# A change to a kernel

A Trainium2 kernel in raw Bass. Each change is traced through the code before it is run; then its result is given, and at the end why.

## The inputs

From the reference program:

~~~python
kernel_name = 'mk_vit_tower_d1_tok_img512_r4_bfeb8d'
~~~

The reference program's inputs, by name, type and shape:

~~~text
x: float32 [64, 1, 128, 128]
L0_tok_W1_w: float32 [128, 256]
L0_tok_W1_b: float32 [128]
L0_tok_W1_sw: float32 [128, 256]
L0_tok_W1_sb: float32 [128]
L0_tok_W2_w: float32 [128, 256]
L0_tok_W2_b: float32 [128]
L0_tok_W2_sw: float32 [128, 256]
L0_tok_W2_sb: float32 [128]
L0_tok_W3_w: float32 [128, 128]
L0_tok_W3_b: float32 [128]
L0_tok_eps_in1: float32 [256]
L0_tok_eps_out1: float32 [128]
L0_tok_eps_in2: float32 [256]
L0_tok_eps_out2: float32 [128]
L0_attn_W_qkv: float32 [128, 256]
L0_attn_W_proj: float32 [128, 128]
L0_attn_b_proj: float32 [128]
L0_ffn_expert_sel: float32 [32, 128]
L0_ffn_keys: float32 [32, 128, 128]
L0_ffn_values: float32 [32, 128, 128]
~~~

## The kernel

This version passes the check below. Parts that the changes do not touch are left out, as marked.

~~~python
from contextlib import ExitStack
import concourse.bass as bass
from concourse import mybir
F32 = mybir.dt.float32
BF16 = mybir.dt.bfloat16
I32 = mybir.dt.int32
U32 = mybir.dt.uint32
ALU = mybir.AluOpType
ACT = mybir.ActivationFunctionType
AX_X = mybir.AxisListType.X
P = 128
def vit_tower_kernel(nc, x_t, w_t, sw_t, w_cols, w3_t, bias_rows, w_qv, w_out, sel_t, keys, values,
                     pos, out):
    HALVES, _, T = x_t.shape
    SEQS, L, D = out.shape
    HID = w_t.shape[-1]
    HEADS, HD = 8, D // 8
    E = keys.shape[1]
    TILES = T // P
    GT = 4
    GROUPS = TILES // GT
    GTOK = GT * P
    GSEQ = GTOK // L
    GB = (3, 3, 2)
    BLOCKS = len(GB)
    BT = tuple(GT * n for n in GB)
    BTM = max(BT)
    LAST = tuple(sum(GB[:b + 1]) - 1 for b in range(BLOCKS))
    FIRST = tuple(GT * (LAST[b] + 1) - BT[b] for b in range(BLOCKS))
    assert LAST[-1] == GROUPS - 1
    SCH = tuple(-(-(2 * bt + E - 1) // GT) for bt in BT)
    CHUNKS = sum(SCH)
    KR = 4
    COMBINE_AT = 20
# ... lines 35 to 40 left out
    HP = 32
    VW = HD + 1
    VROW = 3 * 2 * VW + 64
    assert L == 64 and D == 128 and HID == 128 and HALVES == 2
    EPS = 1e-5
    V_BANK = (6,) * (BLOCKS - 2) + (2, 3)
    N_BANK = (5,) * (BLOCKS - 2) + (1, 5)
    ROW_BANK, HID_BANK, Y_BANK = 0, 4, 2
    def x2_at(g):
        return 0 if g == GROUPS - 1 else 1
    def bank_of(g):
        return 6 if g == GROUPS - 1 else 7
# ... lines 53 to 58 left out
    def block_of(t):
        return max(b for b in range(BLOCKS) if t >= FIRST[b])
    xg_dram = [nc.dram_tensor(f"xg_rows{b}", [SCH[b] * GTOK, D], F32, kind="Internal").ap()
               for b in range(BLOCKS)]
    y_dram = [nc.dram_tensor(f"y_rows{b}", [SCH[b] * GTOK, D], F32, kind="Internal").ap()
               for b in range(BLOCKS)]
    with ExitStack() as ctx:
        def sb(name, shape, dt=F32):
            return ctx.enter_context(nc.sbuf_tensor(name, shape, dt))
        def sem(name):
            return ctx.enter_context(nc.semaphore(name))
        banks = [ctx.enter_context(nc.psum_tensor(f"bank{i}", [P, 512], F32)) for i in range(8)]
# ... lines 71 to 74 left out
        ident = sb("ident", [P, P])
# ... lines 76 to 104 left out
        pos_u = sb("pos_u", [P, 2, TILES], U32)
        etab = sb("etab", [1, BLOCKS, P], I32)
        bmaxsq = sb("bmaxsq", [P, TILES])
        seqmax = sb("seqmax", [TILES // 2, 3, 2])
        seqmax_b = sb("seqmax_b", [TILES // 2, P])
        XS = 2 * T
        arena_a = sb("arena_a", [P, XS])
        xT = arena_a[:, :].rearrange("p (f t) -> p f t", f=2)
        bT = arena_a[:, 0:2 * 2 * GTOK].rearrange("p (u f t) -> p u f t", u=2, f=2)
        probs = arena_a[:, 2 * 2 * GTOK:2 * 2 * GTOK + 4 * GTOK].rearrange("p (r t f j) -> p r t f j", r=4, t=GT, f=2)
        arena_b = sb("arena_b", [P, 10 * 1024 + 512])
        mish = arena_b[:, 0:2 * 4 * GTOK].rearrange("p (u k t) -> p u k t", u=2, k=4)
        XR = 6
        o = 8 * GTOK
        xg = arena_a[:, o:o + XR * GTOK].rearrange("p (u t d) -> p u t d", u=XR, t=GT)
        o += XR * GTOK
        xgT = arena_a[:, o:o + 2 * GTOK].rearrange("p (u t) -> p u t", u=2)
        assert o + 2 * GTOK <= XS
        keyc = sb("keyc", [P, KR, GT, HID])
        hexT = sb("hexT", [P, 2, GTOK])
        yb = sb("yb", [P, 2, GT, D])
        o = 0
        def part(n):
            nonlocal o
            o += n
            return arena_b[:, o - n:o]
        xnT = part(2 * GTOK).rearrange("p (u t) -> p u t", u=2)
        sq = part(GTOK)
        aT = part(2 * 2 * GTOK).rearrange("p (u f t) -> p u f t", u=2, f=2)
        o_sb = part(2 * GTOK).rearrange("p (u t b j d) -> p u t b j d", u=2, t=GT, b=2, j=4)
        o = 2 * 6 * GTOK
        vbd = part(2 * GT * 2 * VROW).rearrange("p (u t b v) -> p u t b v", u=2, t=GT, b=2)
        x2T = part(2 * GTOK).rearrange("p (u t) -> p u t", u=2)
        oT = x2T
        a_tok = sb("a_tok", [P, 2, GT, HEADS, HP])
# ... lines 140 to 144 left out
        mv = sb("mv", [P, 2, GT, 2])
        veps = sb("veps", [P, 2, GT])
        rstd = sb("rstd", [P, 2, GT])
        all_mv = sb("all_mv", [P, TILES, 2])
        sel = sb("sel", [P, 2, GT, E])
        minus_w = sb("minus_w", [P, GT, 2])
        m8 = sb("m8", [P, GT, 8])
# ... lines 152 to 160 left out
        YR, OR = 8, 4
# ... lines 162 to 177 left out
        S = {n: sem(n) for n in names}
# ... lines 179 to 230 left out
        def _(pool):
# ... lines 232 to 246 left out
            pool.tensor_tensor(f_abs[:, :], f_abs[:, :], half[:, 0:6], ALU.pow).then_inc(S["s_powed"], 1)
            def ln1_rstd(n):
                pool.wait_ge(S["ln_eps"], n + 1)
                pool.tensor_tensor(rstd[:, n % 2], veps[:, n % 2], mhalf[:, :], ALU.pow).then_inc(S["ln_rstd"], 1)
            def add_bproj(n):
                pool.wait_ge(S["ln_xn"], GT * (n + 1))
                ts = slice(GT * n, GT * n + GT)
                pool.tensor_tensor(h[:, ts], h[:, ts], bias_b[:, 1].unsqueeze(1).to_broadcast([P, GT, D]), ALU.add)\
                    .then_inc(S["hb_done"], 1)
# ... lines 256 to 265 left out
                    pool.memset(vbd[r, u, :, b, 0:HEADS * VW].rearrange("p t (h v) -> p t h v", v=VW)[:, :, :, HD:VW],
                                1.0).then_inc(S["s_bg"], 1)
            pool.wait_ge(S["s_bg"], 5)
            for n in range(GROUPS):
                ln1_rstd(n)
                if n >= 1:
                    add_bproj(n - 1)
            add_bproj(GROUPS - 1)
            def scatter(b, t, k):
                pool.indirect_dma_start(
                    xg_dram[b], bass.IndirectOffsetOnAxis(ap=pos_u[:, k, t:t + 1], axis=0),
                    xn[:, t, :], None).then_inc(S[f"scat{b}"], 16)
# ... lines 278 to 287 left out
                    for t in range(at, at + BT[b] // 2):
                        for k in range(2):
                            scatter(b, t, k)
            for t in range(TILES):
                if t in FIRST:
                    n = sum(SCH[:block_of(t) + 1])
                    pool.wait_ge(S["y_st0"], 16 * -(-n // 2))
# ... lines 295 to 300 left out
        def _(act):
            def gate_in(n):
                u = n % 2
                act.wait_ge(S["lin_ps"], 2 * n + 1)
                if n >= 2:
                    act.wait_ge(S["m_gi"], n - 1)
                    act.wait_ge(S["m_min"], n - 1)
                act.activation(mish[:, u, 0], banks[2 + 2 * u][:, :], ACT.Identity, bias=bn_col[:, 0:1])\
                   .then_inc(S["m_gate"], 1)
            def gate_exp(n):
                u = n % 2
                act.wait_ge(S["m_min"], n + 1)
                act.activation(mish[:, u, 2], mish[:, u, 2], ACT.Exp).then_inc(S["m_exp"], 1)
            def gate_square(n):
                u = n % 2
                act.wait_ge(S["m_exp"], n + 1)
                act.activation(mish[:, u, 2], mish[:, u, 2], ACT.Square, bias=ones_f[:, 0:1]).then_inc(S["m_square"], 1)
            def gate_log(n):
                u = n % 2
                act.wait_ge(S["m_square"], n + 1)
                act.activation(mish[:, u, 2], mish[:, u, 2], ACT.Ln, bias=ones_f[:, 0:1]).then_inc(S["m_log"], 1)
            def gate_recip(n):
                u = n % 2
                act.wait_ge(S["m_log"], n + 1)
                act.activation(mish[:, u, 2], mish[:, u, 2], ACT.Exp, scale=-1.0).then_inc(S["m_rec"], 1)
            def ln1_apply(n):
                act.wait_ge(S["ln_shift"], n + 1)
                for t in range(GT):
                    act.activation(xn[:, GT * n + t], h[:, GT * n + t], ACT.Identity, bias=shift[:, n % 2, t:t + 1],
                                   scale=rstd[:, n % 2, t:t + 1]).then_inc(S["ln_xn"], 1)
# ... lines 331 to 334 left out
                act.activation(eo_diag[:, a], ident[:, :], ACT.Copy, scale=f_abs[:, a:a + 1]).then_inc(S["s_diag"], 1)
            act.wait_ge(S["s_ones"], 3)
            act.wait_ge(S["s_wn"], 5)
            for n in range(GROUPS + 1):
                if n < GROUPS:
                    gate_in(n)
                if n >= 1:
                    gate_log(n - 1)
                if n < GROUPS:
                    gate_exp(n)
                if n >= 1:
                    gate_recip(n - 1)
                if n < GROUPS:
                    gate_square(n)
                if n >= 3:
                    ln1_apply(n - 3)
            def e_xT(g):
                act.wait_ge(S["xT_in_psum"], g + 1)
                if g >= 2:
                    act.wait_ge(S["qv_in_psum"], GT * (g - 1))
                act.activation(xnT[:, g % 2], banks[0][:, :], ACT.Copy).then_inc(S["xT_copied"], 1)
            def qv_half(q):
                return banks[1 + q][:, :].rearrange("p (t a h d) -> p t a h d", t=2, a=2, h=HEADS)
            def e_sq(g, q):
                if g >= 1:
                    act.wait_ge(S["q_norms"], g)
                act.wait_ge(S["qv_in_psum"], GT * g + 2 * q + 2)
                act.activation(sq[:, 256 * q:256 * q + 256].rearrange("p (t x) -> p t x", t=2),
                               qv_half(q)[:, :, 0].rearrange("p t h d -> p t (h d)"), ACT.Square).then_inc(S["q_squared"], 1)
            def e_q(g, q):
                if g == 0 and q == 0:
                    act.wait_ge(S["tok_zero"], 3)
                if g >= 2:
                    act.wait_ge(S["aT_in_psum"], 2 * (g - 1))
                    act.wait_ge(S["b_rows_done"], 3 * (g - 1))
                act.activation(a_tok[:, g % 2, 2 * q:2 * q + 2, :, 0:HD], qv_half(q)[:, :, 0], ACT.Copy)\
                   .then_inc(S["q_copied"], 1)
            def e_v(g, q):
                if g == 0 and q == 0:
# ... lines 374 to 376 left out
                for b in range(2):
                    r = slice(L * b, L * b + L)
                    act.activation(
                        vbd[r, g % 2, 2 * q:2 * q + 2, b, 0:HEADS * VW]
                        .rearrange("p t (h v) -> p t h v", v=VW)[:, :, :, 0:HD],
                        qv_half(q)[r, :, 1], ACT.Copy).then_inc(S["v_copied"], 1)
            def e_a(g):
                u = g % 2
                act.wait_ge(S["norm_products"], g + 1)
                act.activation(c8[:, u, 1], c8[:, u, 0], ACT.Ln, bias=tiny[:, 0:1]).then_inc(S["root_first"], 1)
                act.wait_ge(S["root_first"], 2 * g + 1)
                act.activation(c8[:, u, 1], c8[:, u, 1], ACT.Exp, scale=0.5).then_inc(S["root_first"], 1)
# ... lines 389 to 394 left out
            def e_aT(g, f):
                act.wait_ge(S["aT_in_psum"], 2 * g + f + 1)
                if g >= 2:
                    act.wait_ge(S["scores_ready"], 2 * (g - 1))
                act.activation(aT[:, g % 2, f], banks[1 + f][:, :], ACT.Copy).then_inc(S["aT_copied"], 1)
            def e_bT(g):
                act.wait_ge(S["bT_in_psum"], 2 * g + 2)
                if g >= 2:
                    act.wait_ge(S["scores_ready"], 2 * (g - 1))
                act.activation(bT[:, g % 2, 1], banks[1][:, :], ACT.Copy).then_inc(S["bT_high_copied"], 1)
            def e_rstd2(g):
                act.wait_ge(S["ln2_eps"], g + 1)
                if g >= 2:
                    act.wait_ge(S["ln2_xn"], GT * (g - 1))
                act.activation(rstd[:, g % 2], veps[:, g % 2], ACT.Ln).then_inc(S["ln2_log"], 1)
                act.wait_ge(S["ln2_log"], g + 1)
                act.activation(rstd[:, g % 2], rstd[:, g % 2], ACT.Exp, scale=-0.5).then_inc(S["ln2_rstd"], 1)
            def e_oT(g):
                act.wait_ge(S["oT_in_psum"], g + 1)
                act.activation(oT[:, 0], banks[bank_of(g)][:, :], ACT.Copy).then_inc(S["oT_copied"], 1)
# ... lines 415 to 420 left out
                    act.wait_ge(S["sel_plus_one"], g)
                act.activation(sel[:, 0].rearrange("p t e -> p (t e)"), banks[bank_of(g)][:, 0:GT * E], ACT.Exp, scale=-1.0)\
                   .then_inc(S["sel_exp"], 1)
            act.wait_ge(S["m_u"], GROUPS - 1)
            e_xT(0)
            ln1_apply(GROUPS - 2)
            for q in range(2):
                e_sq(0, q)
            for q in range(2):
                e_q(0, q)
                e_v(0, q)
            e_a(0)
            ln1_apply(GROUPS - 1)
            e_aT(0, 0)
            e_aT(0, 1)
            e_bT(0)
            for g in range(GROUPS - 1):
                nxt, old = True, g >= 1
                if old:
                    e_oT(g - 1)
# ... lines 441 to 464 left out
                    e_sel(g - 1)
                if nxt:
                    e_bT(g + 1)
            def f_xT(n):
                act.wait_ge(S["rowsT_in_psum"], n + 1)
                if n >= 2:
                    act.wait_ge(S["hidden_ps"], n - 1)
# ... lines 472 to 488 left out
            G = GROUPS - 1
# ... lines 490 to 527 left out
        def _(dve):
# ... lines 529 to 563 left out
            def gate_min(n):
                u = n % 2
                dve.wait_ge(S["m_gate"], n + 1)
                if n >= 2:
                    dve.wait_ge(S["m_u"], n - 1)
                dve.tensor_scalar(mish[:, u, 2], mish[:, u, 0], 20.0, None, ALU.min).then_inc(S["m_min"], 1)
            def gate_inner(n):
                u = n % 2
                dve.wait_ge(S["lin_ps"], 2 * n + 2)
                if n == 0:
                    dve.wait_ge(S["s_wn"], 5)
                if n >= 2:
                    dve.wait_ge(S["m_u"], n - 1)
                dve.scalar_tensor_tensor(out=mish[:, u, 1], in0=banks[3 + 2 * u][:, :], scalar=bn_col[:, 1:2],
                                         in1=mish[:, u, 0], op0=ALU.add, op1=ALU.mult).then_inc(S["m_gi"], 1)
            def gate_out(n):
                u = n % 2
                dve.wait_ge(S["m_rec"], n + 1)
                dve.wait_ge(S["m_gi"], n + 1)
                if n >= 2:
                    dve.wait_ge(S["w3_ps"], n - 1)
                dve.scalar_tensor_tensor(out=mish[:, u, 3], in0=mish[:, u, 2], scalar=0.5, in1=mish[:, u, 1],
                                         op0=ALU.subtract, op1=ALU.mult).then_inc(S["m_u"], 1)
            def ln1_add(n):
                u = n % 2
                ts = slice(GT * n, GT * n + GT)
                if n == 0:
                    dve.wait_ge(S["s_wn"], 6)
                dve.wait_ge(S["w3_ps"], n + 1)
                dve.scalar_tensor_tensor(out=h[:, ts], in0=banks[6 + u][:, :].rearrange("p (t d) -> p t d", t=GT),
                                         scalar=-2.0, in1=base[:, :].unsqueeze(1).to_broadcast([P, GT, D]),
                                         op0=ALU.mult, op1=ALU.add).then_inc(S["h_done"], 1)
# ... lines 596 to 609 left out
            def ln1_shift(n):
                u = n % 2
                dve.wait_ge(S["ln_rstd"], n + 1)
                if n >= 2:
                    dve.wait_ge(S["ln_xn"], GT * (n - 1))
                dve.scalar_tensor_tensor(out=shift[:, u],
                                         in0=all_mv[:, GT * n:GT * n + GT, 0:1].rearrange("p t a -> p (t a)"),
                                         scalar=-1.0, in1=rstd[:, u], op0=ALU.mult, op1=ALU.mult)\
                   .then_inc(S["ln_shift"], 1)
            def seq_norms(i):
                v, ve, vr = (seqmax[:, k] for k in range(3))
                dve.wait_ge(S["n2_ps"], i + 1)
                dve.tensor_reduce(v, banks[(1, 7)[i]][0:TILES // 2, 0:P].rearrange("p (b l) -> p b l", b=2), AX_X, ALU.max)\
                   .then_inc(S["bm_s"], 1)
                dve.wait_ge(S["bm_s"], 4 * i + 1)
                dve.tensor_scalar(ve, v, EPS, None, ALU.add).then_inc(S["bm_s"], 1)
                dve.wait_ge(S["bm_s"], 4 * i + 2)
                dve.reciprocal(vr, ve).then_inc(S["bm_s"], 1)
                dve.wait_ge(S["bm_s"], 4 * i + 3)
                dve.scalar_tensor_tensor(out=seqmax_b[:, :].rearrange("p (b l) -> p b l", b=2),
                                         in0=v.unsqueeze(2).to_broadcast([TILES // 2, 2, L]), scalar=float(D),
                                         in1=vr.unsqueeze(2).to_broadcast([TILES // 2, 2, L]),
                                         op0=ALU.mult, op1=ALU.mult).then_inc(S["bm_s"], 1)
            def seq_norms_out(i):
                dve.wait_ge(S["bm_ps"], i + 1)
                dve.tensor_copy(bmaxsq[:, TILES // 2 * i:TILES // 2 * (i + 1)], banks[(1, 7)[i]][:, P:P + TILES // 2])\
                   .then_inc(S["bm_dve"], 1)
            def d_v(g):
                u = g % 2
                dve.wait_ge(S["q_squared"], 2 * g + 2)
# ... lines 640 to 645 left out
                    dve.wait_ge(S["aT_in_psum"], 2 * (g - 1))
                dve.tensor_copy(a_tok[:, u, :, :, HD:HD + 1].rearrange("p t h x -> p (t h) x"),
                                v8[:, u].unsqueeze(2)).then_inc(S["q_rows_done"], 1)
            for n in range(GROUPS + 2):
                if n < GROUPS:
                    gate_min(n)
                if 1 <= n <= GROUPS:
                    gate_inner(n - 1)
                if n >= 2:
                    ln1_add(n - 2)
                if n >= 3:
                    ln1_shift(n - 3)
                if 1 <= n <= GROUPS:
                    gate_out(n - 1)
                if n >= 2:
                    ln1_stats(n - 2)
                if n == GROUPS // 2 + 2:
                    seq_norms(0)
                if n == GROUPS // 2 + 3:
                    seq_norms_out(0)
            def d_cx(g):
                u = g % 2
                dve.wait_ge(S["seq_norm_ps"], g + 1)
                if g % (GROUPS // 2) == 0:
                    dve.wait_ge(S["bm_dve"], g // (GROUPS // 2) + 1)
                dve.tensor_tensor(c8[:, u, 0].rearrange("p (t h) -> p t h", t=GT),
                                  banks[0][:, 0:GT * HEADS].rearrange("p (t h) -> p t h", t=GT),
                                  bmaxsq[:, GT * g:GT * g + GT].unsqueeze(2).to_broadcast([P, GT, HEADS]),
                                  ALU.mult).then_inc(S["norm_products"], 1)
# ... lines 675 to 694 left out
            def d_bT(g):
                dve.wait_ge(S["bT_in_psum"], 2 * g + 1)
                if g >= 2:
                    dve.wait_ge(S["scores_ready"], 2 * (g - 1))
                dve.tensor_copy(bT[:, g % 2, 0], banks[0][:, :]).then_inc(S["bT_low_copied"], 1)
# ... lines 700 to 710 left out
            def d_ln2(g):
# ... lines 712 to 721 left out
                for t in range(GT):
                    dve.bn_aggr(mv[:, u, t, :], stats[:, t, :]).then_inc(S["ln2_mv"], 1)
                dve.wait_ge(S["ln2_mv"], GT * (g + 1))
                dve.tensor_scalar(veps[:, u], mv[:, u, :, 1:2].rearrange("p t a -> p (t a)"), EPS, None, ALU.add)\
                   .then_inc(S["ln2_eps"], 1)
            def d_ln2_apply(g):
                dve.wait_ge(S["ln2_rstd"], g + 1)
                for t in range(GT):
                    dve.tensor_scalar(xn[:, GT * g + t], h[:, GT * g + t], mv[:, g % 2, t, 0:1],
                                      rstd[:, g % 2, t:t + 1], ALU.subtract, ALU.mult).then_inc(S["ln2_xn"], 1)
            def d_top(g):
                dve.wait_ge(S["sel_exp"], g + 1)
                dve.tensor_scalar(sel[:, 1], sel[:, 0], -1.0, 1.0, ALU.mult, ALU.subtract).then_inc(S["sel_plus_one"], 1)
# ... lines 735 to 782 left out
            def key_copy(n):
# ... lines 784 to 790 left out
                    skip_runtime_bounds_check_because="1 to E of the E experts begin at or before a unit, and d_etab takes one off")
                for t, e in enumerate(experts):
                    dve.tensor_copy(keyc[:, n % KR, t:t + 1, :], keys_sb[:, bass.ds(e, 1), :]).then_inc(S["keys_copied"], 1)
            d_v(0)
            d_cx(0)
            ln1_shift(GROUPS - 1)
            d_cc(0)
            d_bT(0)
            for g in range(GROUPS - 1):
                nxt, old = True, g >= 1
                if g - 2 in LAST:
                    b = LAST.index(g - 2)
# ... lines 803 to 808 left out
                    d_ln2(g - 1)
                if nxt:
                    d_v(g + 1)
                if old:
                    d_ln2_apply(g - 1)
                if nxt:
                    d_cx(g + 1)
                d_o(g, 0)
                if nxt:
                    d_cc(g + 1)
                d_o(g, 1)
                if nxt:
                    d_bT(g + 1)
                if old:
                    d_top(g - 1)
                if g == 0:
                    seq_norms(1)
                    seq_norms_out(1)
            def combine(t):
                g = t // GT
                dve.wait_ge(S[f"gat{t % YR}"], 32 * (t // YR + 1))
# ... lines 830 to 836 left out
            G = GROUPS - 1
# ... lines 838 to 862 left out
        def _(pe):
            def linear(n):
                u = n % 2
                pe.wait_ge(S[f"ld_x{n}"], 16)
                for a in range(2):
                    if n >= 2:
                        pe.wait_ge(S["m_gate" if a == 0 else "m_gi"], n - 1)
                    for f in range(2):
                        mm = pe.matmul(banks[2 + 2 * u + a][:, :], wn_t[:, a, f, :],
                                       xT[:, f, GTOK * n:GTOK * n + GTOK], start=(f == 0), stop=(f == 1))
                    mm.then_inc(S["lin_ps"], 1)
            def embed(n):
                u = n % 2
                pe.wait_ge(S["m_u"], n + 1)
                if n >= 2:
                    pe.wait_ge(S["h_done"], n - 1)
                for t in range(GT):
                    mm = pe.matmul(banks[6 + u][:, D * t:D * t + D], mish[:, u, 3, P * t:P * t + P], w3T[:, :],
                                   start=True, stop=True)
                mm.then_inc(S["w3_ps"], 1)
# ... lines 883 to 895 left out
            def t_qv(g):
                pe.wait_ge(S["xT_copied"], g + 1)
                pe.wait_ge(S["ld_attn"], 16 * 4)
                if g >= 1:
                    pe.wait_ge(S["bT_high_copied"], g)
                    pe.wait_ge(S["aT_copied"], 2 * g)
                for t in range(GT):
                    pe.matmul(banks[1 + t // 2][:, 256 * (t % 2):256 * (t % 2) + 256], xnT[:, g % 2, P * t:P * t + P],
                              wqv[:, :], start=True, stop=True)\
                      .then_inc(S["qv_in_psum"], 1)
            def t_a2(g):
                pe.wait_ge(S["q_norms"], g + 1)
                pe.wait_ge(S["xT_copied"], g + 1)
                pe.matmul(banks[0][:, 0:GT * HEADS], seq_ones[:, :], v8[:, g % 2], start=True, stop=True)\
                  .then_inc(S["seq_norm_ps"], 1)
            def t_at(g, f):
                pe.wait_ge(S["q_rows_done"], g + 1)
                pe.wait_ge(S["q_copied"], 2 * (g + 1))
                pe.wait_ge(S["v_copied"], GT * g + 2 * f + 2)
                for t in range(GT):
                    mm = pe.transpose(banks[1 + f][:, P * t:P * t + P],
                                      a_tok[:, g % 2, t, 4 * f:4 * f + 4, :].rearrange("p h x -> p (h x)"),
                                      ident[:, :])
                mm.then_inc(S["aT_in_psum"], 1)
            def t_bt(g, f):
                pe.wait_ge(S["b_rows_done"], 3 * (g + 1))
                pe.wait_ge(S["aT_copied"], 2 * g + 1)
                for t in range(GT):
                    mm = pe.transpose(banks[f][:, P * t:P * t + P],
                                      b_tok[:, g % 2, t, 4 * f:4 * f + 4, :].rearrange("p h x -> p (h x)"),
                                      ident[:, :])
                mm.then_inc(S["bT_in_psum"], 1)
            def t_s(g, p):
                if p == 0:
                    pe.wait_ge(S["bT_low_copied"], g + 1)
                    pe.wait_ge(S["bT_high_copied"], g + 1)
                    pe.wait_ge(S["aT_copied"], 2 * (g + 1))
# ... lines 933 to 959 left out
                mm.then_inc(S["heads_in_psum"], 1)
            def t_ot(g):
                if g == 0:
                    pe.wait_ge(S["bm_dve"], 2)
                pe.wait_ge(S["heads_done"], 2 * (g + 1))
                if g == GROUPS - 1:
                    pe.wait_ge(S["probs_ready"], 4 * GROUPS)
# ... lines 967 to 1027 left out
                pe.matmul(n_ps[0:1, P:2 * P], ecol[:, 0:1], ident[:, :], start=True, stop=True)\
                  .then_inc(S["tile_expert_ps"], 1)
            def t_n2(i):
                pe.wait_ge(S["ln_mv"], TILES // 2 * (i + 1))
                pe.transpose(banks[(1, 7)[i]][0:TILES // 2, 0:P],
                             all_mv[:, TILES // 2 * i:TILES // 2 * (i + 1), 1:2].rearrange("p t a -> p (t a)"), ident[:, :])\
                  .then_inc(S["n2_ps"], 1)
            def t_bm(i):
                pe.wait_ge(S["bm_s"], 4 * (i + 1))
                pe.transpose(banks[(1, 7)[i]][:, P:P + TILES // 2], seqmax_b[:, :], ident[0:TILES // 2, 0:TILES // 2])\
                  .then_inc(S["bm_ps"], 1)
            for n in range(GROUPS + 2):
                if n < GROUPS:
                    linear(n)
                if n >= 2:
                    embed(n - 2)
                if n == GROUPS // 2 + 2:
                    t_n2(0)
                if n == GROUPS // 2 + 3:
                    t_bm(0)
                if n == GROUPS:
                    t_x(0)
            pe.wait_ge(S["m_gate"], GROUPS - 1)
            pe.wait_ge(S["bm_dve"], 1)
            t_qv(0)
            t_a2(0)
            t_at(0, 0)
            t_at(0, 1)
            t_bt(0, 0)
            t_bt(0, 1)
            for g in range(GROUPS - 1):
                nxt, old = True, g >= 1
                if old:
                    t_ot(g - 1)
# ... lines 1062 to 1064 left out
                    t_count(LAST.index(g - 2))
                    t_before(LAST.index(g - 2))
                t_s(g, 0)
                if g - 2 in LAST:
                    t_first(LAST.index(g - 2))
                    t_row(LAST.index(g - 2))
                if old:
                    t_y(g - 1)
                if nxt:
                    t_qv(g + 1)
                t_s(g, 1)
                if g == 0:
                    t_n2(1)
                t_o(g, 0)
                if nxt:
                    t_a2(g + 1)
                    t_at(g + 1, 0)
                if old:
                    t_x2(g - 1)
                t_o(g, 1)
                if nxt:
                    t_at(g + 1, 1)
                if old:
                    t_l(g - 1)
                if nxt:
                    t_bt(g + 1, 0)
                    t_bt(g + 1, 1)
                if g == 0:
                    t_bm(1)
            def f_tp(n):
                pe.wait_ge(S[f"xg_l{n % XR}"], 16 * (n // XR + 1))
                if n == 0:
# ... lines 1097 to 1131 left out
            G = GROUPS - 1
# ... lines 1133 to 1173 left out
def kernel(**inputs):
# ... lines 1175 to 1178 left out
    seqs, _, high, wide = a["x"].shape
# ... lines 1180 to 1211 left out
    args = [nc.dram_tensor(k, v.shape, mybir.dt.from_np(v.dtype), kind="ExternalInput").ap()
            for k, v in arrays.items()]
    args.append(nc.dram_tensor("tokens_out", (seqs, tokens, emb), F32, kind="ExternalOutput").ap())
# ... lines 1215 to 1218 left out
~~~

## The check

Each version is built for the chip and then run in the instruction-level simulator with its race detector on. The run must end, and the outputs must be finite and agree with the reference within bounds. A version can fail by a data race, a semaphore race, a deadlock, NaN or inf, wrong values, a read of memory that it has not written, or a refusal by the build. The simulator fills memory that was never written with NaN and refuses most reads of bytes that still belong to an earlier tile. The race detector takes semaphore waits and drains, with what follows from them, as order. Queue order serves between TensorE's matmuls and transposes, except in the row-tile case below; on another engine it does not order a compute instruction's write after an earlier compute instruction's read, whatever the distance. It also counts as data races, when nothing orders them, two engines on one PSUM bank and 32-partition quadrant, reads included; two matmuls from different row tiles of one tiling mode into one bank and quadrant; and two Pool instructions in which different Q7 cores both read or both write the same 16 partitions, the cores being counted from each operand's start partition. A wait on an engine's compute instruction covers its earlier compute instructions. Most reads of SBUF or PSUM bytes last written under another tensor's name are refused, padding included.

## Change 1, to the kernel above

~~~diff
--- before.py
+++ after.py
@@ -43,9 +43,13 @@
     VROW = 3 * 2 * VW + 64
     assert L == 64 and D == 128 and HID == 128 and HALVES == 2
     EPS = 1e-5
+    NORMS = ((0, 8, 1, 0), (8, 12, 7, 0), (20, 12, 0, P))
+    NORM_GROUPS = tuple(first // GT for first, _, _, _ in NORMS)
     V_BANK = (6,) * (BLOCKS - 2) + (2, 3)
     N_BANK = (5,) * (BLOCKS - 2) + (1, 5)
     ROW_BANK, HID_BANK, Y_BANK = 0, 4, 2
+    def qv_bank(g, q):
+        return (1, 0 if g == 0 else 2)[q]
     def x2_at(g):
         return 0 if g == GROUPS - 1 else 1
     def bank_of(g):
@@ -105,14 +109,14 @@
         pos_u = sb("pos_u", [P, 2, TILES], U32)
         etab = sb("etab", [1, BLOCKS, P], I32)
         bmaxsq = sb("bmaxsq", [P, TILES])
-        seqmax = sb("seqmax", [TILES // 2, 3, 2])
-        seqmax_b = sb("seqmax_b", [TILES // 2, P])
+        seqmax = sb("seqmax", [12, 3, 2])
+        seqmax_b = sb("seqmax_b", [12, P])
         XS = 2 * T
         arena_a = sb("arena_a", [P, XS])
         xT = arena_a[:, :].rearrange("p (f t) -> p f t", f=2)
         bT = arena_a[:, 0:2 * 2 * GTOK].rearrange("p (u f t) -> p u f t", u=2, f=2)
         probs = arena_a[:, 2 * 2 * GTOK:2 * 2 * GTOK + 4 * GTOK].rearrange("p (r t f j) -> p r t f j", r=4, t=GT, f=2)
-        arena_b = sb("arena_b", [P, 10 * 1024 + 512])
+        arena_b = sb("arena_b", [P, 25 * GTOK + 96])
         mish = arena_b[:, 0:2 * 4 * GTOK].rearrange("p (u k t) -> p u k t", u=2, k=4)
         XR = 6
         o = 8 * GTOK
@@ -120,10 +124,13 @@
         o += XR * GTOK
         xgT = arena_a[:, o:o + 2 * GTOK].rearrange("p (u t) -> p u t", u=2)
         assert o + 2 * GTOK <= XS
-        keyc = sb("keyc", [P, KR, GT, HID])
-        hexT = sb("hexT", [P, 2, GTOK])
-        yb = sb("yb", [P, 2, GT, D])
-        o = 0
+        keyc = arena_b[:, 0:KR * GTOK].rearrange("p (u t d) -> p u t d", u=KR, t=GT)
+        o = KR * GTOK
+        hexT = arena_b[:, o:o + 2 * GTOK].rearrange("p (u t) -> p u t", u=2)
+        o += 2 * GTOK
+        yb = arena_b[:, o:o + 2 * GTOK].rearrange("p (u t d) -> p u t d", u=2, t=GT)
+        o += 2 * GTOK
+        assert o == 2 * 4 * GTOK
         def part(n):
             nonlocal o
             o += n
@@ -132,7 +139,6 @@
         sq = part(GTOK)
         aT = part(2 * 2 * GTOK).rearrange("p (u f t) -> p u f t", u=2, f=2)
         o_sb = part(2 * GTOK).rearrange("p (u t b j d) -> p u t b j d", u=2, t=GT, b=2, j=4)
-        o = 2 * 6 * GTOK
         vbd = part(2 * GT * 2 * VROW).rearrange("p (u t b v) -> p u t b v", u=2, t=GT, b=2)
         x2T = part(2 * GTOK).rearrange("p (u t) -> p u t", u=2)
         oT = x2T
@@ -145,6 +151,8 @@
         mv = sb("mv", [P, 2, GT, 2])
         veps = sb("veps", [P, 2, GT])
         rstd = sb("rstd", [P, 2, GT])
+        veps2 = sb("veps2", [P, 2, GT])
+        rstd2 = sb("rstd2", [P, 2, GT])
         all_mv = sb("all_mv", [P, TILES, 2])
         sel = sb("sel", [P, 2, GT, E])
         minus_w = sb("minus_w", [P, GT, 2])
@@ -247,6 +255,8 @@
             pool.tensor_tensor(f_abs[:, :], f_abs[:, :], half[:, 0:6], ALU.pow).then_inc(S["s_powed"], 1)
             def ln1_rstd(n):
                 pool.wait_ge(S["ln_eps"], n + 1)
+                if n >= 2:
+                    pool.wait_ge(S["ln_xn"], GT * (n - 1))
                 pool.tensor_tensor(rstd[:, n % 2], veps[:, n % 2], mhalf[:, :], ALU.pow).then_inc(S["ln_rstd"], 1)
             def add_bproj(n):
                 pool.wait_ge(S["ln_xn"], GT * (n + 1))
@@ -266,11 +276,14 @@
                     pool.memset(vbd[r, u, :, b, 0:HEADS * VW].rearrange("p t (h v) -> p t h v", v=VW)[:, :, :, HD:VW],
                                 1.0).then_inc(S["s_bg"], 1)
             pool.wait_ge(S["s_bg"], 5)
-            for n in range(GROUPS):
+            for n in range(5):
                 ln1_rstd(n)
-                if n >= 1:
+                if 1 <= n <= 3:
                     add_bproj(n - 1)
-            add_bproj(GROUPS - 1)
+            for n in range(5, GROUPS):
+                ln1_rstd(n)
+                add_bproj(n - 2)
+            add_bproj(GROUPS - 2)
             def scatter(b, t, k):
                 pool.indirect_dma_start(
                     xg_dram[b], bass.IndirectOffsetOnAxis(ap=pos_u[:, k, t:t + 1], axis=0),
@@ -288,6 +301,8 @@
                     for t in range(at, at + BT[b] // 2):
                         for k in range(2):
                             scatter(b, t, k)
+                if b == 0:
+                    add_bproj(GROUPS - 1)
             for t in range(TILES):
                 if t in FIRST:
                     n = sum(SCH[:block_of(t) + 1])
@@ -335,39 +350,26 @@
                 act.activation(eo_diag[:, a], ident[:, :], ACT.Copy, scale=f_abs[:, a:a + 1]).then_inc(S["s_diag"], 1)
             act.wait_ge(S["s_ones"], 3)
             act.wait_ge(S["s_wn"], 5)
-            for n in range(GROUPS + 1):
-                if n < GROUPS:
-                    gate_in(n)
-                if n >= 1:
-                    gate_log(n - 1)
-                if n < GROUPS:
-                    gate_exp(n)
-                if n >= 1:
-                    gate_recip(n - 1)
-                if n < GROUPS:
-                    gate_square(n)
-                if n >= 3:
-                    ln1_apply(n - 3)
             def e_xT(g):
                 act.wait_ge(S["xT_in_psum"], g + 1)
                 if g >= 2:
                     act.wait_ge(S["qv_in_psum"], GT * (g - 1))
                 act.activation(xnT[:, g % 2], banks[0][:, :], ACT.Copy).then_inc(S["xT_copied"], 1)
-            def qv_half(q):
-                return banks[1 + q][:, :].rearrange("p (t a h d) -> p t a h d", t=2, a=2, h=HEADS)
+            def qv_half(g, q):
+                return banks[qv_bank(g, q)][:, :].rearrange("p (t a h d) -> p t a h d", t=2, a=2, h=HEADS)
             def e_sq(g, q):
                 if g >= 1:
                     act.wait_ge(S["q_norms"], g)
                 act.wait_ge(S["qv_in_psum"], GT * g + 2 * q + 2)
                 act.activation(sq[:, 256 * q:256 * q + 256].rearrange("p (t x) -> p t x", t=2),
-                               qv_half(q)[:, :, 0].rearrange("p t h d -> p t (h d)"), ACT.Square).then_inc(S["q_squared"], 1)
+                               qv_half(g, q)[:, :, 0].rearrange("p t h d -> p t (h d)"), ACT.Square).then_inc(S["q_squared"], 1)
             def e_q(g, q):
                 if g == 0 and q == 0:
                     act.wait_ge(S["tok_zero"], 3)
                 if g >= 2:
                     act.wait_ge(S["aT_in_psum"], 2 * (g - 1))
                     act.wait_ge(S["b_rows_done"], 3 * (g - 1))
-                act.activation(a_tok[:, g % 2, 2 * q:2 * q + 2, :, 0:HD], qv_half(q)[:, :, 0], ACT.Copy)\
+                act.activation(a_tok[:, g % 2, 2 * q:2 * q + 2, :, 0:HD], qv_half(g, q)[:, :, 0], ACT.Copy)\
                    .then_inc(S["q_copied"], 1)
             def e_v(g, q):
                 if g == 0 and q == 0:
@@ -379,7 +381,7 @@
                     act.activation(
                         vbd[r, g % 2, 2 * q:2 * q + 2, b, 0:HEADS * VW]
                         .rearrange("p t (h v) -> p t h v", v=VW)[:, :, :, 0:HD],
-                        qv_half(q)[r, :, 1], ACT.Copy).then_inc(S["v_copied"], 1)
+                        qv_half(g, q)[r, :, 1], ACT.Copy).then_inc(S["v_copied"], 1)
             def e_a(g):
                 u = g % 2
                 act.wait_ge(S["norm_products"], g + 1)
@@ -406,9 +408,9 @@
                 act.wait_ge(S["ln2_eps"], g + 1)
                 if g >= 2:
                     act.wait_ge(S["ln2_xn"], GT * (g - 1))
-                act.activation(rstd[:, g % 2], veps[:, g % 2], ACT.Ln).then_inc(S["ln2_log"], 1)
+                act.activation(rstd2[:, g % 2], veps2[:, g % 2], ACT.Ln).then_inc(S["ln2_log"], 1)
                 act.wait_ge(S["ln2_log"], g + 1)
-                act.activation(rstd[:, g % 2], rstd[:, g % 2], ACT.Exp, scale=-0.5).then_inc(S["ln2_rstd"], 1)
+                act.activation(rstd2[:, g % 2], rstd2[:, g % 2], ACT.Exp, scale=-0.5).then_inc(S["ln2_rstd"], 1)
             def e_oT(g):
                 act.wait_ge(S["oT_in_psum"], g + 1)
                 act.activation(oT[:, 0], banks[bank_of(g)][:, :], ACT.Copy).then_inc(S["oT_copied"], 1)
@@ -421,19 +423,35 @@
                     act.wait_ge(S["sel_plus_one"], g)
                 act.activation(sel[:, 0].rearrange("p t e -> p (t e)"), banks[bank_of(g)][:, 0:GT * E], ACT.Exp, scale=-1.0)\
                    .then_inc(S["sel_exp"], 1)
-            act.wait_ge(S["m_u"], GROUPS - 1)
-            e_xT(0)
-            ln1_apply(GROUPS - 2)
-            for q in range(2):
-                e_sq(0, q)
-            for q in range(2):
-                e_q(0, q)
-                e_v(0, q)
+            for n in range(GROUPS - 1):
+                gate_in(n)
+                if n >= 1:
+                    gate_log(n - 1)
+                gate_exp(n)
+                if n >= 1:
+                    gate_recip(n - 1)
+                gate_square(n)
+                if 3 <= n <= 5:
+                    ln1_apply(n - 3)
+                if n == 5:
+                    e_xT(0)
+            e_sq(0, 0)
+            e_sq(0, 1)
+            e_q(0, 0)
+            e_q(0, 1)
+            gate_in(GROUPS - 1)
+            e_v(0, 0)
+            gate_log(GROUPS - 2)
+            e_v(0, 1)
+            gate_exp(GROUPS - 1)
+            gate_recip(GROUPS - 2)
             e_a(0)
-            ln1_apply(GROUPS - 1)
+            gate_square(GROUPS - 1)
             e_aT(0, 0)
             e_aT(0, 1)
+            gate_log(GROUPS - 1)
             e_bT(0)
+            gate_recip(GROUPS - 1)
             for g in range(GROUPS - 1):
                 nxt, old = True, g >= 1
                 if old:
@@ -465,6 +483,8 @@
                     e_sel(g - 1)
                 if nxt:
                     e_bT(g + 1)
+                if g + 3 < GROUPS:
+                    ln1_apply(g + 3)
             def f_xT(n):
                 act.wait_ge(S["rowsT_in_psum"], n + 1)
                 if n >= 2:
@@ -617,23 +637,24 @@
                                          scalar=-1.0, in1=rstd[:, u], op0=ALU.mult, op1=ALU.mult)\
                    .then_inc(S["ln_shift"], 1)
             def seq_norms(i):
-                v, ve, vr = (seqmax[:, k] for k in range(3))
+                first, n, bank, c = NORMS[i]
+                v, ve, vr = (seqmax[0:n, k] for k in range(3))
                 dve.wait_ge(S["n2_ps"], i + 1)
-                dve.tensor_reduce(v, banks[(1, 7)[i]][0:TILES // 2, 0:P].rearrange("p (b l) -> p b l", b=2), AX_X, ALU.max)\
+                dve.tensor_reduce(v, banks[bank][0:n, c:c + P].rearrange("p (b l) -> p b l", b=2), AX_X, ALU.max)\
                    .then_inc(S["bm_s"], 1)
                 dve.wait_ge(S["bm_s"], 4 * i + 1)
                 dve.tensor_scalar(ve, v, EPS, None, ALU.add).then_inc(S["bm_s"], 1)
                 dve.wait_ge(S["bm_s"], 4 * i + 2)
                 dve.reciprocal(vr, ve).then_inc(S["bm_s"], 1)
                 dve.wait_ge(S["bm_s"], 4 * i + 3)
-                dve.scalar_tensor_tensor(out=seqmax_b[:, :].rearrange("p (b l) -> p b l", b=2),
-                                         in0=v.unsqueeze(2).to_broadcast([TILES // 2, 2, L]), scalar=float(D),
-                                         in1=vr.unsqueeze(2).to_broadcast([TILES // 2, 2, L]),
+                dve.scalar_tensor_tensor(out=seqmax_b[0:n, :].rearrange("p (b l) -> p b l", b=2),
+                                         in0=v.unsqueeze(2).to_broadcast([n, 2, L]), scalar=float(D),
+                                         in1=vr.unsqueeze(2).to_broadcast([n, 2, L]),
                                          op0=ALU.mult, op1=ALU.mult).then_inc(S["bm_s"], 1)
             def seq_norms_out(i):
+                first, n, bank, c = NORMS[i]
                 dve.wait_ge(S["bm_ps"], i + 1)
-                dve.tensor_copy(bmaxsq[:, TILES // 2 * i:TILES // 2 * (i + 1)], banks[(1, 7)[i]][:, P:P + TILES // 2])\
-                   .then_inc(S["bm_dve"], 1)
+                dve.tensor_copy(bmaxsq[:, first:first + n], banks[bank][:, c + P:c + P + n]).then_inc(S["bm_dve"], 1)
             def d_v(g):
                 u = g % 2
                 dve.wait_ge(S["q_squared"], 2 * g + 2)
@@ -646,28 +667,11 @@
                     dve.wait_ge(S["aT_in_psum"], 2 * (g - 1))
                 dve.tensor_copy(a_tok[:, u, :, :, HD:HD + 1].rearrange("p t h x -> p (t h) x"),
                                 v8[:, u].unsqueeze(2)).then_inc(S["q_rows_done"], 1)
-            for n in range(GROUPS + 2):
-                if n < GROUPS:
-                    gate_min(n)
-                if 1 <= n <= GROUPS:
-                    gate_inner(n - 1)
-                if n >= 2:
-                    ln1_add(n - 2)
-                if n >= 3:
-                    ln1_shift(n - 3)
-                if 1 <= n <= GROUPS:
-                    gate_out(n - 1)
-                if n >= 2:
-                    ln1_stats(n - 2)
-                if n == GROUPS // 2 + 2:
-                    seq_norms(0)
-                if n == GROUPS // 2 + 3:
-                    seq_norms_out(0)
             def d_cx(g):
                 u = g % 2
                 dve.wait_ge(S["seq_norm_ps"], g + 1)
-                if g % (GROUPS // 2) == 0:
-                    dve.wait_ge(S["bm_dve"], g // (GROUPS // 2) + 1)
+                if g in NORM_GROUPS:
+                    dve.wait_ge(S["bm_dve"], NORM_GROUPS.index(g) + 1)
                 dve.tensor_tensor(c8[:, u, 0].rearrange("p (t h) -> p t h", t=GT),
                                   banks[0][:, 0:GT * HEADS].rearrange("p (t h) -> p t h", t=GT),
                                   bmaxsq[:, GT * g:GT * g + GT].unsqueeze(2).to_broadcast([P, GT, HEADS]),
@@ -722,13 +726,13 @@
                 for t in range(GT):
                     dve.bn_aggr(mv[:, u, t, :], stats[:, t, :]).then_inc(S["ln2_mv"], 1)
                 dve.wait_ge(S["ln2_mv"], GT * (g + 1))
-                dve.tensor_scalar(veps[:, u], mv[:, u, :, 1:2].rearrange("p t a -> p (t a)"), EPS, None, ALU.add)\
+                dve.tensor_scalar(veps2[:, u], mv[:, u, :, 1:2].rearrange("p t a -> p (t a)"), EPS, None, ALU.add)\
                    .then_inc(S["ln2_eps"], 1)
             def d_ln2_apply(g):
                 dve.wait_ge(S["ln2_rstd"], g + 1)
                 for t in range(GT):
                     dve.tensor_scalar(xn[:, GT * g + t], h[:, GT * g + t], mv[:, g % 2, t, 0:1],
-                                      rstd[:, g % 2, t:t + 1], ALU.subtract, ALU.mult).then_inc(S["ln2_xn"], 1)
+                                      rstd2[:, g % 2, t:t + 1], ALU.subtract, ALU.mult).then_inc(S["ln2_xn"], 1)
             def d_top(g):
                 dve.wait_ge(S["sel_exp"], g + 1)
                 dve.tensor_scalar(sel[:, 1], sel[:, 0], -1.0, 1.0, ALU.mult, ALU.subtract).then_inc(S["sel_plus_one"], 1)
@@ -791,11 +795,36 @@
                     skip_runtime_bounds_check_because="1 to E of the E experts begin at or before a unit, and d_etab takes one off")
                 for t, e in enumerate(experts):
                     dve.tensor_copy(keyc[:, n % KR, t:t + 1, :], keys_sb[:, bass.ds(e, 1), :]).then_inc(S["keys_copied"], 1)
+            for n in range(GROUPS - 1):
+                gate_min(n)
+                if n >= 1:
+                    gate_inner(n - 1)
+                if n >= 2:
+                    ln1_add(n - 2)
+                if n >= 3:
+                    ln1_shift(n - 3)
+                if n >= 1:
+                    gate_out(n - 1)
+                if n >= 2:
+                    ln1_stats(n - 2)
+                if n == 4:
+                    seq_norms(0)
+                if n == 5:
+                    seq_norms_out(0)
+            gate_inner(GROUPS - 2)
             d_v(0)
+            gate_min(GROUPS - 1)
+            ln1_add(GROUPS - 3)
             d_cx(0)
-            ln1_shift(GROUPS - 1)
+            gate_inner(GROUPS - 1)
             d_cc(0)
+            gate_out(GROUPS - 2)
             d_bT(0)
+            seq_norms(1)
+            gate_out(GROUPS - 1)
+            ln1_add(GROUPS - 2)
+            seq_norms_out(1)
+            ln1_shift(4)
             for g in range(GROUPS - 1):
                 nxt, old = True, g >= 1
                 if g - 2 in LAST:
@@ -809,21 +838,31 @@
                     d_ln2(g - 1)
                 if nxt:
                     d_v(g + 1)
+                if g == 0:
+                    ln1_add(GROUPS - 1)
+                if 1 <= g <= 3:
+                    ln1_shift(g + 4)
                 if old:
                     d_ln2_apply(g - 1)
                 if nxt:
                     d_cx(g + 1)
                 d_o(g, 0)
+                if g == 3:
+                    seq_norms(2)
                 if nxt:
                     d_cc(g + 1)
                 d_o(g, 1)
+                if g == 3:
+                    seq_norms_out(2)
+                if g == 1:
+                    ln1_stats(GROUPS - 1)
                 if nxt:
                     d_bT(g + 1)
+                if g == 0:
+                    ln1_stats(GROUPS - 3)
+                    ln1_stats(GROUPS - 2)
                 if old:
                     d_top(g - 1)
-                if g == 0:
-                    seq_norms(1)
-                    seq_norms_out(1)
             def combine(t):
                 g = t // GT
                 dve.wait_ge(S[f"gat{t % YR}"], 32 * (t // YR + 1))
@@ -876,6 +915,8 @@
                 pe.wait_ge(S["m_u"], n + 1)
                 if n >= 2:
                     pe.wait_ge(S["h_done"], n - 1)
+                if n == GROUPS - 1:
+                    pe.wait_ge(S["bm_dve"], 2)
                 for t in range(GT):
                     mm = pe.matmul(banks[6 + u][:, D * t:D * t + D], mish[:, u, 3, P * t:P * t + P], w3T[:, :],
                                    start=True, stop=True)
@@ -896,22 +937,29 @@
             def t_qv(g):
                 pe.wait_ge(S["xT_copied"], g + 1)
                 pe.wait_ge(S["ld_attn"], 16 * 4)
+                if g == 0:
+                    pe.wait_ge(S["bm_dve"], 1)
                 if g >= 1:
                     pe.wait_ge(S["bT_high_copied"], g)
                     pe.wait_ge(S["aT_copied"], 2 * g)
                 for t in range(GT):
-                    pe.matmul(banks[1 + t // 2][:, 256 * (t % 2):256 * (t % 2) + 256], xnT[:, g % 2, P * t:P * t + P],
+                    pe.matmul(banks[qv_bank(g, t // 2)][:, 256 * (t % 2):256 * (t % 2) + 256], xnT[:, g % 2, P * t:P * t + P],
                               wqv[:, :], start=True, stop=True)\
                       .then_inc(S["qv_in_psum"], 1)
             def t_a2(g):
                 pe.wait_ge(S["q_norms"], g + 1)
                 pe.wait_ge(S["xT_copied"], g + 1)
+                if g == 0:
+                    pe.wait_ge(S["q_copied"], 2)
+                    pe.wait_ge(S["v_copied"], GT)
                 pe.matmul(banks[0][:, 0:GT * HEADS], seq_ones[:, :], v8[:, g % 2], start=True, stop=True)\
                   .then_inc(S["seq_norm_ps"], 1)
             def t_at(g, f):
                 pe.wait_ge(S["q_rows_done"], g + 1)
                 pe.wait_ge(S["q_copied"], 2 * (g + 1))
                 pe.wait_ge(S["v_copied"], GT * g + 2 * f + 2)
+                if g == 0 and f == 1:
+                    pe.wait_ge(S["m_gate"], GROUPS - 1)
                 for t in range(GT):
                     mm = pe.transpose(banks[1 + f][:, P * t:P * t + P],
                                       a_tok[:, g % 2, t, 4 * f:4 * f + 4, :].rearrange("p h x -> p (h x)"),
@@ -920,12 +968,20 @@
             def t_bt(g, f):
                 pe.wait_ge(S["b_rows_done"], 3 * (g + 1))
                 pe.wait_ge(S["aT_copied"], 2 * g + 1)
+                if g == 4:
+                    pe.wait_ge(S["bm_dve"], 3)
                 for t in range(GT):
                     mm = pe.transpose(banks[f][:, P * t:P * t + P],
                                       b_tok[:, g % 2, t, 4 * f:4 * f + 4, :].rearrange("p h x -> p (h x)"),
                                       ident[:, :])
                 mm.then_inc(S["bT_in_psum"], 1)
             def t_s(g, p):
+                if g == 0:
+                    pe.wait_ge(S["m_gi"], GROUPS - 1 + p)
+                    if p == 0:
+                        pe.wait_ge(S["m_gate"], GROUPS)
+                    else:
+                        pe.wait_ge(S["h_done"], GROUPS - 1)
                 if p == 0:
                     pe.wait_ge(S["bT_low_copied"], g + 1)
                     pe.wait_ge(S["bT_high_copied"], g + 1)
@@ -960,7 +1016,7 @@
                 mm.then_inc(S["heads_in_psum"], 1)
             def t_ot(g):
                 if g == 0:
-                    pe.wait_ge(S["bm_dve"], 2)
+                    pe.wait_ge(S["h_done"], GROUPS)
                 pe.wait_ge(S["heads_done"], 2 * (g + 1))
                 if g == GROUPS - 1:
                     pe.wait_ge(S["probs_ready"], 4 * GROUPS)
@@ -1028,33 +1084,40 @@
                 pe.matmul(n_ps[0:1, P:2 * P], ecol[:, 0:1], ident[:, :], start=True, stop=True)\
                   .then_inc(S["tile_expert_ps"], 1)
             def t_n2(i):
-                pe.wait_ge(S["ln_mv"], TILES // 2 * (i + 1))
-                pe.transpose(banks[(1, 7)[i]][0:TILES // 2, 0:P],
-                             all_mv[:, TILES // 2 * i:TILES // 2 * (i + 1), 1:2].rearrange("p t a -> p (t a)"), ident[:, :])\
+                first, n, bank, c = NORMS[i]
+                pe.wait_ge(S["ln_mv"], first + n)
+                if i == 1:
+                    pe.wait_ge(S["h_done"], GROUPS - 2)
+                if i == 2:
+                    pe.wait_ge(S["norm_products"], NORM_GROUPS[i])
+                pe.transpose(banks[bank][0:n, c:c + P],
+                             all_mv[:, first:first + n, 1:2].rearrange("p t a -> p (t a)"), ident[:, :])\
                   .then_inc(S["n2_ps"], 1)
             def t_bm(i):
+                first, n, bank, c = NORMS[i]
                 pe.wait_ge(S["bm_s"], 4 * (i + 1))
-                pe.transpose(banks[(1, 7)[i]][:, P:P + TILES // 2], seqmax_b[:, :], ident[0:TILES // 2, 0:TILES // 2])\
+                pe.transpose(banks[bank][:, c + P:c + P + n], seqmax_b[0:n, :], ident[0:n, 0:n])\
                   .then_inc(S["bm_ps"], 1)
-            for n in range(GROUPS + 2):
-                if n < GROUPS:
-                    linear(n)
+            for n in range(GROUPS - 1):
+                linear(n)
                 if n >= 2:
                     embed(n - 2)
-                if n == GROUPS // 2 + 2:
+                if n == 4:
                     t_n2(0)
-                if n == GROUPS // 2 + 3:
+                if n == 5:
                     t_bm(0)
-                if n == GROUPS:
                     t_x(0)
-            pe.wait_ge(S["m_gate"], GROUPS - 1)
-            pe.wait_ge(S["bm_dve"], 1)
-            t_qv(0)
+                if n == 6:
+                    t_qv(0)
+            linear(GROUPS - 1)
+            embed(GROUPS - 3)
             t_a2(0)
             t_at(0, 0)
             t_at(0, 1)
+            t_n2(1)
             t_bt(0, 0)
             t_bt(0, 1)
+            embed(GROUPS - 2)
             for g in range(GROUPS - 1):
                 nxt, old = True, g >= 1
                 if old:
@@ -1065,6 +1128,8 @@
                     t_count(LAST.index(g - 2))
                     t_before(LAST.index(g - 2))
                 t_s(g, 0)
+                if g == 0:
+                    t_bm(1)
                 if g - 2 in LAST:
                     t_first(LAST.index(g - 2))
                     t_row(LAST.index(g - 2))
@@ -1072,25 +1137,27 @@
                     t_y(g - 1)
                 if nxt:
                     t_qv(g + 1)
+                if g == 0:
+                    embed(GROUPS - 1)
                 t_s(g, 1)
-                if g == 0:
-                    t_n2(1)
                 t_o(g, 0)
                 if nxt:
                     t_a2(g + 1)
                     t_at(g + 1, 0)
+                    if g == 3:
+                        t_n2(2)
                 if old:
                     t_x2(g - 1)
                 t_o(g, 1)
                 if nxt:
                     t_at(g + 1, 1)
+                if g == 3:
+                    t_bm(2)
                 if old:
                     t_l(g - 1)
                 if nxt:
                     t_bt(g + 1, 0)
                     t_bt(g + 1, 1)
-                if g == 0:
-                    t_bm(1)
             def f_tp(n):
                 pe.wait_ge(S[f"xg_l{n % XR}"], 16 * (n // XR + 1))
                 if n == 0:
~~~

### Trace

**Step 1. Hunks in order.**
- Header: `NORMS` = (first, n, bank, column) for 8+12+12 tiles; `NORM_GROUPS` = (0,2,5); `qv_bank` sends the second half of group 0 to bank 0.
- SBUF: `seqmax` and `seqmax_b` get 12 partitions. `keyc`, `hexT` and `yb` move onto `mish`, and `xnT`…`vbd` move after it. `arena_b` is 25*GTOK+96. New `veps2`, `rstd2`.
- Pool: `ln1_rstd` waits on `ln_xn`; the `add_bproj` calls are spread out, the last after block 0's scatters.
- ACT: the gate loop ends at n=6, gate 7 is woven into attention group 0, and `ln1_apply(3..7)` move into the loop.
- DVE: the same split, with three `seq_norms` and late `ln1_shift` and `ln1_stats`.
- PE: waits added in `embed`, `t_qv`, `t_a2`, `t_at`, `t_bt`, `t_s`, `t_ot` and `t_n2`; calls reordered.

**Step 2. Sizes.** NORMS covers 32 tiles, so GROUPS=8 and GTOK=512. VROW = 3*2*17+64 = 166. The parts start at 4096: `xnT` to 5120, `sq` 5632, `aT` 7680, `o_sb` 8704, `vbd` (+2656) 11360, `x2T` 12384. The arena holds 12896, leaving 512 for any part in the lines left out. The three separate tensors held 4096 floats, and the arena grew by 2144, so total space falls.

**Step 3. `mish` aliasing.** The removed ACT wait `m_u, GROUPS - 1` guarded `xnT` on `mish`; they are now disjoint. Can `keyc`, `hexT` or `yb` be written over a live `mish`? The last reader is `embed(7)`. `ln1_add(7)` waits `w3_ps` 8 in DVE trip g=0, before any key copy. The DVE's own reads in `gate_out` are behind `m_u` 8, which `embed(7)` waited for. The writers of `hexT` and `yb` are partly left out but belong to the stage after attention. All views share one tensor name.

**Step 4. `arena_a`.** `bT` covers floats 0..2047 (x columns of linear 0..3) and `probs` 2048..4095 (linear 4..7). `linear(7)` is issued before `t_bt(0,0)`, and the copies into `bT` wait on `bT_in_psum`, which covers the earlier matmuls.

**Step 5. Banks 0, 1 and 2, group 0.** `t_n2(0)` writes bank 1 at n=4; `t_qv(0)` waits `bm_dve` 1. Its second half goes to bank 0 behind `xT_copied` 1. `t_a2(0)` overwrites bank 0: `q_copied` 2 and `v_copied` 4 close all the ACT reads, the squares being earlier on ACT. `t_at(0,0)` overwrites bank 1 after `v_copied` 2 and `q_copied` 2. `t_at(0,1)` writes bank 2, last held by `linear(6)`; `m_gate` 7 closes that. `t_qv(1)` returns to banks 1 and 2 behind `bT_high_copied` 1 and `aT_copied` 2.

**Step 6. Banks 3 to 7.** `linear(6)` left bank 3 (`m_gi` 7); `linear(7)` left bank 4 (`m_gate` 8) and bank 5 (`m_gi` 8). `embed(6)` leaves bank 6 (`h_done` 7). `t_s(0,0)` and `t_s(0,1)` wait for exactly these in pairs; which banks they write is left out. Bank 7: `embed(5)`, read by `ln1_add(5)`; `t_n2(1)` waits `h_done` 6; `t_bm(1)` waits `bm_s` 8; `embed(7)` waits `bm_dve` 2; `t_ot(0)` waits `h_done` 8.

**Step 7. Third norm batch in bank 0.** Does `t_n2(2)` collide with `d_cx(4)` reading columns 0..31? The Trainium skill's PSUM page has collisions go by bank and quadrant, so disjoint columns do not help. `norm_products` 5 orders them. `t_bm(2)` waits `bm_s` 12, and `t_bt(4,0)` waits `bm_dve` 3. Columns 128..255 and 256..267 fit. Banks of `t_x2(2)` and `t_o(3,1)` are left out. These are plain one-shot transposes, and `t_a2(4)` has `start=True, stop=True`, so no accumulation is open in bank 0 to be disturbed.

**Step 8. Prologue progress.** `t_x(0)` follows `t_bm(0)`, whose `bm_s` 4 comes from DVE n=4. ACT's `e_xT(0)` at n=5 needs only that. After n=6, DVE `d_v(0)` needs `q_squared` 2, from `t_qv(0)`, before `linear(7)`. `gate_exp(7)` needs `m_min` 8, right after `d_v(0)`. `d_cx(0)` follows `ln1_add(5)`, fed by `embed(5)`, before `t_a2(0)`. `gate_out(6)` needs `m_rec` 7, issued before `e_a(0)`. `gate_out(7)` needs `m_rec` 8, after `e_bT(0)`, which needs `bT_in_psum` 2; that waits only for `aT_copied` 1 and the b rows. `seq_norms_out(1)` needs `t_bm(1)`, after `t_s(0,0)`, whose printed waits are already met. No cycle.

**Step 9. LN1 chain across Pool, ACT and DVE.** `ln1_shift(4)` needs `ln_rstd` 5; Pool needs `ln_xn` 12, from `ln1_apply(2)` at ACT n=5. Trip g=1: `ln1_shift(5)` needs `ln_rstd` 6; Pool needs `ln_xn` 16 (apply 3, end of ACT g=0) and `ln_eps` 6 (DVE g=0). Trip g=3: `ln1_shift(7)` needs `ln_rstd` 8, from `ln_eps` 8 (DVE g=1) and `ln_xn` 24 (apply 5, ACT g=2). `ln1_apply(7)` at g=4 follows. `add_bproj(6)` needs `ln_xn` 28 from g=3, before block 0's positions exist. `add_bproj(7)` after the scatters serves only group 7, handled after the loop.

**Step 10. Same-engine reuse.** Could `ln1_stats(5..7)` overwrite `veps` under Pool's read? Stats 5 and 6 follow `ln1_shift(4)` (`ln_rstd` 5, more than the 4 and 5 needed); stats 7 follows `ln1_shift(5)` (`ln_rstd` 6). `rstd` reuse is closed by Pool's `ln_xn` wait, which covers DVE's shift through `ln_shift`. `seqmax` and `seqmax_b` are reused after `bm_ps` of the previous batch, which followed `bm_s`. `stats` is shared with LN2: `d_ln2` waits `ln2_mv` after its aggregates; the matching wait in `ln1_stats` is left out. The new `veps2` is written by `d_ln2` before `e_rstd2` reads it.

**Step 11. Norm coverage and g=3 progress.** `d_cx(0)` and `d_cx(1)` use tiles 0..7, `d_cx(2)` waits `bm_dve` 2, and `d_cx(5)` waits 3, met at g=3. Batches need `ln_mv` 8, 20 and 32, from stats 1, 4 and 7, all issued earlier. `t_n2(2)` stalls PE until `d_cx(4)`, which needs `t_a2(4)`, already issued. `seq_norms(2)` comes before `seq_norms_out(2)`, so `t_bm(2)` is not behind its own consumer.

**Step 12. Weighing.** No printed line leaves an access open or a wait unreachable. The riskiest new access is `t_n2(2)` into bank 0 beside `d_cx(4)`, closed by the wait for `norm_products` 5. What remains is in lines left out, such as the `ln_xn` wait in `t_x` and the waits in `ln1_stats`. The forecast is a pass.

Verdict before the run: it passes the check (chance of passing: 82 in 100).

### Result

The version passed the check. It also gave the right result on a Trainium2 chip.

## Why change 1 passed

A near version failed with a data race:

~~~text
PsumBankConflict: PSUM bank conflict (core 0): DVE READ(bank0) and the earlier PE WRITE(bank0) both use PSUM bank 0, partitions 0-31, and nothing orders them: the earlier instruction is PE instruction #623 and engine DVE is only synchronized with PE instructions through #622.
Prior Instruction I-5078 :  PE Matmult wait:S[ln_mv]>=32 out=[dt.float32@bank0_set+128:[[512, 12], [1, 128]]] in=[dt.float32@ident_set:[[128, 128], [1, 128]], dt.float32@all_mv_set+41:[[64, 128], [2, 12]]] start_tensor_calc=True stop_tensor_calc=True is_transpose=True tile_size=(128, 32) tile_position=(0, 0)  update:S[n2_ps]++1
[cut]
~~~

From that version to this one:

~~~diff
--- before.py
+++ after.py
@@ -847,12 +847,12 @@
                 if nxt:
                     d_cx(g + 1)
+                d_o(g, 0)
                 if g == 3:
                     seq_norms(2)
-                d_o(g, 0)
+                if nxt:
+                    d_cc(g + 1)
+                d_o(g, 1)
                 if g == 3:
                     seq_norms_out(2)
-                if nxt:
-                    d_cc(g + 1)
-                d_o(g, 1)
                 if g == 1:
                     ln1_stats(GROUPS - 1)
@@ -1089,4 +1089,6 @@
                 if i == 1:
                     pe.wait_ge(S["h_done"], GROUPS - 2)
+                if i == 2:
+                    pe.wait_ge(S["norm_products"], NORM_GROUPS[i])
                 pe.transpose(banks[bank][0:n, c:c + P],
                              all_mv[:, first:first + n, 1:2].rearrange("p t a -> p (t a)"), ident[:, :])\
@@ -1142,9 +1144,7 @@
                 if nxt:
                     t_a2(g + 1)
+                    t_at(g + 1, 0)
                     if g == 3:
                         t_n2(2)
-                    t_at(g + 1, 0)
-                    if g == 3:
-                        t_bm(2)
                 if old:
                     t_x2(g - 1)
@@ -1152,4 +1152,6 @@
                 if nxt:
                     t_at(g + 1, 1)
+                if g == 3:
+                    t_bm(2)
                 if old:
                     t_l(g - 1)
~~~

Bank 0 in trip g=3 is where this could most easily break. `t_a2(4)` writes columns 0 to 31, `d_cx(4)` reads them on DVE, and the third norm batch, `(20, 12, 0, P)`, puts its transpose in the same bank from column 128. Disjoint columns give no protection. The Trainium skill's PSUM page makes bank × 32-partition quadrant the unit, reads included, and the check applies the same rule.

The line that keeps it right is `pe.wait_ge(S["norm_products"], NORM_GROUPS[i])` for `i == 2`. It waits for 5, which only `d_cx(4)` completes.

The near version lacked that wait. Its `t_n2(2)` waited only for `S[ln_mv]>=32`, as the message prints, and stood straight after `t_a2(4)`. The message gives PE instruction #623 as the transpose, with its output on 12 partitions and 128 columns from bank 0 + 128, and DVE synchronized only through #622. The DVE reader's own id is cut; likely it is `d_cx(4)`, whose wait on `seq_norm_ps` reaches #622, likely `t_a2(4)`.

Moving `t_at(4, 0)` ahead of the transpose would not order it after the read, since none of its printed waits follows `d_cx(4)` (not run alone). Later, `bm_dve` 3 holds `t_bt(4, 0)` until the copy out of bank 0 is done.

The trace in hindsight. The forecast was right. Step 7 decided it: it asked about `t_n2(2)` beside `d_cx(4)` and closed the question with `norm_products` 5, the very wait the near version lacks. One phrase is false. Step 10 says "`ln_rstd` 5, more than the 4 and 5 needed": stats 5 needs 4 and stats 6 needs 5, so for stats 6 the value is exactly enough. Steps 6 and 7 left the banks of `t_s`, `t_x2` and `t_o` open, step 10 the wait in `ln1_stats`, and step 12 the wait in `t_x`. The pass settles these for the check, and the chip run gave the right result. Step 9's remark on when block 0's positions exist rested on left-out lines.

To carry over. When small transposes are placed in spare columns of a PSUM bank that another engine is still reading, look for a wait that covers that reader's completion before the PE write; disjoint columns do not order the pair, nor does a wait on the transpose's own input unless it also covers that read.
